# A change to a kernel

A Trainium2 kernel in Tile for eight cores. Each change is traced through the code before it is run; then its result is given, and at the end why.

## The inputs

From the reference program:

~~~python
kernel_name = 'mk_xattn_seq_d1_seqx_r4_d19f26'
~~~

The reference program's inputs, by name, type and shape, before any split over the cores:

~~~text
x: bfloat16 [32, 256, 256]
ctx_768: bfloat16 [32, 120, 192]
L0_xattn_wq1: bfloat16 [256, 1024]
L0_xattn_wk1: bfloat16 [256, 1024]
L0_xattn_wv1: bfloat16 [256, 1024]
L0_xattn_wo1: bfloat16 [1024, 256]
L0_xattn_bo1: bfloat16 [256]
L0_xattn_g1: bfloat16 [256]
L0_xattn_b1: bfloat16 [256]
L0_xattn_wq2: bfloat16 [256, 1024]
L0_xattn_wk2: bfloat16 [192, 1024]
L0_xattn_wv2: bfloat16 [192, 1024]
L0_xattn_wo2: bfloat16 [1024, 256]
L0_xattn_bo2: bfloat16 [256]
L0_xattn_g2: bfloat16 [256]
L0_xattn_b2: bfloat16 [256]
L0_xattn_w_ff1: bfloat16 [256, 2048]
L0_xattn_b_ff1: bfloat16 [2048]
L0_xattn_w_ff2: bfloat16 [1024, 256]
L0_xattn_b_ff2: bfloat16 [256]
L0_xattn_g3: bfloat16 [256]
L0_xattn_b3: bfloat16 [256]
~~~

## The kernel

This version passes the check below.

~~~python
import concourse.bass as bass
import concourse.tile as tile
from concourse import mybir
from concourse.libnrt import ArmIdentity, PhysicalAddress, get_dma_mask_from_physical, logical_to_physical_core_id
from concourse.masks import make_identity
BF = mybir.dt.bfloat16
F32 = mybir.dt.float32
I32 = mybir.dt.int32
ACT = mybir.ActivationFunctionType
ALU = mybir.AluOpType
AX = mybir.AxisListType
P = "L0_xattn_"
NB = 4
NV = 2
H = 16
SK2 = 120
EPS = 1e-5
SCALE = 64 ** -0.5
GROUPS = [list(range(8))]
PE = mybir.EngineType.PE
RLO, RHI = 2.0**-100, 2.0**100
WARM, WARM2 = 10, 1
ARMS = 512
def routes():
    table, incs = [], set()
    for k in range(ARMS):
        arm = ArmIdentity(k, n=ARMS)
        r = arm.logical % 8
        phys = logical_to_physical_core_id(arm.logical - r, arm.node_id_4, trn_type="TRN2")
        mask = get_dma_mask_from_physical(k % 128, phys)
        incs.add((r, bin(mask).count("1")))
        table.append((r, PhysicalAddress.from_phys(phys, node_id=arm.node_id_4), mask))
    assert len(incs) == 8, incs
    return table, sum(n for r, n in incs if r)
ROUTE, NSEND = routes()
ORDER = """
    L1.0// cT1/a/0 cT0/a/1 W//2 KF.2// KR.2/a/ KF.3// KR.3/a/ X1.0// pA//3 H1.0//0 KF.0// KR.0/a/ L1.1// KF.1// Q.0.0/a/2
    X1.1// Q.0.2/a/1 Q.0.3/a/3 K.0.0/a/0 Q.0.1/a/2 K.0.2/a/1 V.0.1.0/a/3 H1.1//0 K.0.1/a/2 KR.1/a/ Q.1.0/v/1 K.0.3/a/3
    L1.2// V.0.1.1/a/0 pB//2 S1.0.0// V.0.0.0/v/1 K.1.0/v/3 X1.2// Q.1.1/a/0 VF.1//21 VR.1/av/ S1.0.1// V.1.1.0/v/3
    A1.0.0//02 V.0.0.1/a/1 Q.1.3/a/3 VF.0//02 S1.0.2// L1.3// VR.0/vv/ H1.2//1 V.1.0.1/a/3 V.1.0.0/a/0 S1.0.3// K.1.2/v/2
    A1.0.1//31 K.2.0/a/0 V.1.1.1/v/2 A1.0.3//31 Q.1.2/a/0 X1.3// S1.1.0// Q.2.0/v/2 A1.0.2//30 C1.0// Q.2.3/a/1 K.2.1/a/2
    K.1.1/a/3 H1.3//1 S1.1.2// V.2.1.1/v/0 K.1.3/v/2 Q.2.1/a/3 Q.2.2/a/1 T1.0.0/va/02 S1.1.1// T1.0.1/vv/31 A1.1.0//02
    O1.0.0//3 S1.1.3// K.2.3/v/1 V.2.0.0/v/0 K.3.0/a/2 S1.2.0// A1.1.2//31 O1.0.1//0 A1.1.3//23 V.2.1.0/a/1 Q.3.0/a/0
    S1.2.1// X2.0// A1.1.1//12 C1.1// V.3.0.0/a/3 V.3.1.0/v/0 S1.3.0// T1.1.1/vv/12 A1.2.0//30 K.2.2/a/1 V.2.0.1/a/2
    H2.0//3 V.3.1.1/a/0 S1.2.2// T1.1.0/vv/12 Q.3.1/v/3 K.3.1/v/0 A1.2.1//12 S1.2.3// O1.1.0//3 K.3.2/a/0 A1.2.2//12
    A1.2.3//30 C1.2// S1.3.1// Q.3.2/v/1 A1.3.0//23 K.3.3/a/0 S1.3.2// T1.2.0/vv/12 Q.3.3/v/0 A1.3.1//31 O1.1.1//2
    S1.3.3// T1.2.1/vv/03 V.3.0.1/v/1 Q2.0.0/a/2 Q2.0.1/a/0 X2.1// A1.3.2//31 A1.3.3//20 C1.3// S2.0.0// H2.1//3 O1.2.0//1
    Q2.0.3/a/2 A2.0.0//03 O1.2.1//1 Q2.0.2/a/2 Q2.1.0/a/0 A2.0.1//31 S2.0.1// T1.3.1/vv/20 Q2.1.1/v/3 Q2.1.3/a/1 VF.2//20
    X2.2// VR.2/av/ T1.3.0/va/31 S2.1.0// H2.2//2 A2.0.3//03 O1.3.0//1 Q2.1.2/a/2 Q2.2.0/a/0 A2.0.2//31 C2.0// S2.1.1//
    A2.1.0//20 O1.3.1//3 T2.0.0/aa/12 A2.1.2//03 Q2.2.2/a/1 X2.3// Q2.2.1/a/2 Q2.2.3/a/0 A2.1.1//31 S2.2.0// A2.1.3//20
    C2.1// O2.0.0//3 T2.0.1/aa/12 T2.1.1/vv/03 S2.2.1// H2.3//1 A2.2.0//20 O2.0.1//3 Q2.3.0/a/1 Q2.3.1/a/2 A2.2.3//03
    VF.3//12 VR.3/av/ T2.1.0/va/03 S2.3.0// X3.0// A2.2.1//12 O2.1.0//0 Q2.3.2/a/3 Q2.3.3/a/1 A2.2.2//20 C2.2// O2.1.1//3
    T2.2.1/av/12 T2.2.0/av/03 S2.3.1// H3.0//1 X3.1// A2.3.0//20 O2.2.0//3 F.0.0//1 F.0.1//2 F.0.2//0 O2.2.1//3 F.0.3//1
    F.0.4//2 F.0.5//0 F.0.6//3 F.0.7//1 H3.1//2 Y.0.0//0 A2.3.2//31 F.1.0//2 F.1.1//0 X3.2// F.1.2//3 F.1.3//1 F.1.4//2
    F.1.5//0 F.1.6//3 H3.2//1 F.1.7//2 Y.0.1//0 A2.3.3//31 Y.1.0//2 A2.3.1//03 C2.3// F.2.0//1 F.2.1//2 F.2.2//0 F.2.3//3
    T2.3.0/av/12 F.2.4//0 T2.3.1/av/31 O2.3.0//2 O2.3.1//0 F.2.5//3 F.2.6//1 X3.3// F.2.7//2 Y.1.1//0 Y.2.0//3 H3.3//1
    Y.2.1//2 F.3.0//0 F.3.1//3 F.3.2//1 F.3.3//2 F.3.4//0 F.3.5//3 G.3.0.3//12 Y.3.0//0 G.3.1.3//31 Y.3.1//2
""".split()
def input_shard_spec():
    ax = ("core_a", "core_b", "hbm")
    return {"x": (ax, None, None), "ctx_768": (ax, None, None)}
def kernel(tc, ins, outs):
    nc = tc.nc
    x, ctxd, out = ins["x"], ins["ctx_768"], outs[0]
    W = {k[len(P):]: v for k, v in ins.items() if k.startswith(P)}
    import contextlib
    es = contextlib.ExitStack()
    with es:
        const = es.enter_context(tc.sbuf_pool(name="const", bufs=1))
        work = es.enter_context(tc.sbuf_pool(name="work", bufs=2))
        ps = es.enter_context(tc.psum_pool(name="ps", bufs=2))
        xs = const.tile([128, NB, 2, 256], BF, name="xs")
        rowsA = const.tile([4, 128], BF, name="rowsA")
        rowsB = const.tile([24, 128], BF, name="rowsB")
        ctx = const.tile([SK2, NB, 192], BF, name="ctx")
        wkv2_t = const.tile([128, 4096], BF, name="wkv2")
        wqk1_t = const.tile([128, 4096], BF, name="wqk1")
        def half(t, i):
            return t[:, i * 2048 : (i + 1) * 2048].rearrange("p (c n) -> p c n", c=2)
        wkv2 = {n: (wkv2_t[:, i * 1536 : i * 1536 + 1024], wkv2_t[:, i * 1536 + 1024 : i * 1536 + 1536]) for i, n in enumerate(["wk2", "wv2"])}
        wq1, wk1 = half(wqk1_t, 0), half(wqk1_t, 1)
        wvq_t = const.tile([128, 4096], BF, name="wvq")
        wv1, wq2 = half(wvq_t, 0), half(wvq_t, 1)
        v1_t = const.tile([128, NV * 2 * H * 65], BF, name="v1")
        v1_all = v1_t[:].rearrange("p (i t h d) -> p i t h d", i=NV, t=2, h=H)
        v1 = [v1_all[:, i] for i in range(NV)]
        Gs = [t[:, 0:4096].rearrange("p (r f) -> p r f", r=8) for t in (wkv2_t, wqk1_t, wvq_t, v1_t)]
        def load_x(b, e=nc.sync):
            e.dma_start(out=xs[:, b], in_=x[b].rearrange("(p t) d -> p t d", t=2))
        def load_to(dst, name, kp, e=nc.sync):
            e.dma_start(out=dst, in_=W[name][:, :].rearrange("(c p) n -> p c n", p=kp))
        def load_w(name, kp, kc, n):
            t = const.tile([kp, kc, n], BF, name=name)
            load_to(t[:], name, kp)
            return t
        def load_again():
            for n, t in (("wq1", wq1), ("wk1", wk1), ("wv1", wv1), ("wq2", wq2)):
                load_to(t, n, 128, nc.gpsimd)
            nc.vector.memset(v1_all[:, :, :, :, 64:65], 1.0)
        wz = const.tile([128, 256], BF, name="wz")
        nc.vector.memset(wz[:], 0.0)
        ident = const.tile([128, 128], BF, name="ident")
        make_identity(nc, ident[:])
        mhalf = const.tile([128, 2], F32, name="mhalf")
        nc.gpsimd.memset(mhalf[:], -0.5)
        ones = const.tile([128, 1], F32, name="ones")
        nc.gpsimd.memset(ones[:], 1.0)
        nc.sync.dma_start(out=ctx[:], in_=ctxd[:, :, :].flatten().rearrange("(p t d) -> p t d", t=NB, d=192))
        cT = const.tile([128, 2, NB * SK2], BF, name="cT")
        def load_kv2(n):
            full, rest = wkv2[n]
            nc.sync.dma_start(out=full[:, 0:512], in_=W[n][64:192, 0:512])
            nc.sync.dma_start(out=full[:, 512:1024], in_=W[n][0:128, 512:1024])
            nc.sync.dma_start(out=rest[0:64, :], in_=W[n][0:64, 0:512])
            nc.sync.dma_start(out=rest[64:128, :], in_=W[n][128:192, 512:1024])
        load_x(0, nc.scalar)
        load_kv2("wk2")
        for i, n in enumerate(["g1", "b1"]):
            nc.gpsimd.dma_start(out=rowsA[2 * i : 2 * i + 2, :], in_=W[n][:].rearrange("(c p) -> c p", p=128))
        load_to(wq1, "wq1", 128, nc.gpsimd)
        load_to(wk1, "wk1", 128, nc.gpsimd)
        load_x(1)
        load_to(wv1, "wv1", 128)
        load_kv2("wv2")
        for i, n in enumerate(["g2", "b2", "g3", "b3"]):
            nc.sync.dma_start(out=rowsB[2 * i : 2 * i + 2, :], in_=W[n][:].rearrange("(c p) -> c p", p=128))
        nc.sync.dma_start(out=rowsB[8:24, :], in_=W["b_ff1"][:].rearrange("(c p) -> c p", p=128))
        bvec = {}
        for n in ["bo1", "bo2", "b_ff2"]:
            t = const.tile([128, 256], BF, name="bc_" + n)
            nc.sync.dma_start(out=t[:], in_=W[n][:].unsqueeze(0).to_broadcast([128, 256]))
            bvec[n] = t
        load_x(2)
        load_x(3)
        wo1 = load_w("wo1", 128, 8, 256)
        load_to(wq2, "wq2", 128)
        wo2 = load_w("wo2", 128, 8, 256)
        wf1 = load_w("w_ff1", 128, 2, 2048)
        wf2 = load_w("w_ff2", 128, 8, 256)
        pcolA = const.tile([128, 4], F32, name="pcolA")
        pcolB = const.tile([128, 24], F32, name="pcolB")
        def pc(i):
            return pcolA[:, i : i + 1] if i < 4 else pcolB[:, i - 4 : i - 3]
        rall = const.tile([128, 2, NB, 8, 4], F32, name="rall")
        side = {"evac": "a", "banks": [], "ring": 3, "S": 1}
        def evac(o, i):
            if side["evac"] == "v":
                nc.vector.tensor_copy(o, i)
            else:
                nc.scalar.copy(o, i)
        def mm_tile(shape, dt, name):
            if side["banks"]:
                k = side["banks"].pop(0)
            else:
                k = side["ring"]
                side["ring"] = (k + 1) % 4
            return ps.tile(shape, dt, name=name, tag=f"mm{k}", bufs=1)
        def s_tile():
            side["S"] ^= 1
            return ps.tile([128, 2, 2, 256], F32, name="S", tag=f"S{side['S']}", bufs=1)
        v2 = const.tile([SK2, NB, H, 65], BF, name="v2")
        nc.vector.memset(v1_all[:, :, :, :, 64:65], 1.0)
        nc.vector.memset(v2[:, :, :, 64:65], 1.0)
        k2T = const.tile([128, 8, NB * SK2], BF, name="k2T")
        def u_warm(n):
            pw = mm_tile([128, 2, 256], F32, "pw")
            for k in range(n):
                nc.tensor.matmul(pw[:, k % 2, :], lhsT=wz[:, 0:128], rhs=wz[:], start=True, stop=True)
        def u_pcol(k):
            r, n = (rowsA, 4) if k == 0 else (rowsB, 24)
            pt = mm_tile([128, n], BF, "pt")
            nc.tensor.transpose(pt[:], r[:], ident[0:n, 0:n])
            nc.vector.tensor_copy(pcolA[:] if k == 0 else pcolB[:], pt[:])
        T = {}
        def ln_stats(src, key, t):
            if (key, "st") not in T:
                nb = 4 if key[0] == "h1" else 2
                T[key, "st"] = work.tile([128, 2, 6], F32, name="st", bufs=6)
                T[key, "mv"] = work.tile([128, 2, 2], F32, name="mv", bufs=6)
                T[key, "rs"] = work.tile([128, 2], F32, name="rs", bufs=6)
                T[key, "xn"] = work.tile([128, 2, 256], BF, name="xn" + key[0], bufs=nb)
            st, mv = T[key, "st"], T[key, "mv"]
            nc.vector.bn_stats(st[:, t, :], src[:, t, :])
            nc.vector.bn_aggr(mv[:, t, :], st[:, t, :])
        def ln_rstd(key):
            mv, rs = T[key, "mv"], T[key, "rs"]
            nc.gpsimd.tensor_scalar(rs[:], mv[:, :, 1], EPS, None, ALU.add)
            nc.gpsimd.tensor_tensor(rs[:], rs[:], mhalf[:], ALU.pow)
        def u_xn(src, key, bias=None):
            mv, rs, xn = T[key, "mv"], T[key, "rs"], T[key, "xn"]
            for t in range(2):
                nc.vector.tensor_scalar(xn[:, t, :], src[:, t, :], mv[:, t, 0:1], rs[:, t : t + 1], ALU.subtract, ALU.mult)
            if bias:
                nc.gpsimd.tensor_tensor(src[:], src[:], bvec[bias][:].unsqueeze(1).to_broadcast([128, 2, 256]), ALU.add)
        def u_hT(key, gi):
            xn = T[key, "xn"]
            tr = mm_tile([128, 2, 256], BF, "trh")
            for c in range(2):
                for t in range(2):
                    nc.tensor.transpose(tr[:, c, t * 128 : (t + 1) * 128], xn[:, t, c * 128 : (c + 1) * 128], ident[:])
            hT = work.tile([128, 2, 256], BF, name="hT", bufs=6)
            for c in range(2):
                nc.vector.tensor_scalar(
                    hT[:, c, :], tr[:, c, :], pc(4 * gi + c), pc(4 * gi + 2 + c), ALU.mult, ALU.add
                )
            T[key, "hT"] = hT
        def u_projT(w, hkey, okey, m2):
            hT = T[hkey, "hT"]
            if okey not in T:
                T[okey] = work.tile([128, 8, 256], BF, name=okey[0], bufs=2)
            o = T[okey]
            pm = mm_tile([128, 2, 256], F32, "pm")
            for mi in range(2):
                m = m2 * 2 + mi
                for c in range(2):
                    nc.tensor.matmul(pm[:, mi, :], lhsT=w[:, c, m * 128 : (m + 1) * 128], rhs=hT[:, c, :], start=c == 0, stop=c == 1)
            evac(o[:, m2 * 2 : m2 * 2 + 2, :], pm[:])
        def u_v1(b, t, hf):
            hT = T[("h1", b), "hT"]
            pm = mm_tile([128, 512], F32, "pv")
            for c in range(2):
                nc.tensor.matmul(pm[:], lhsT=hT[:, c, t * 128 : (t + 1) * 128], rhs=wv1[:, c, hf * 512 : (hf + 1) * 512], start=c == 0, stop=c == 1)
            evac(v1[b % NV][:, t, hf * 8 : hf * 8 + 8, 0:64], pm[:].rearrange("p (h d) -> p h d", d=64))
        def u_cT(c):
            tr = mm_tile([128, NB, SK2], BF, "trc")
            for t in range(NB):
                nc.tensor.transpose(tr[:, t, :], ctx[:, t, c * 64 : c * 64 + 128], ident[0:SK2, 0:SK2])
            evac(cT[:, c, :].rearrange("p (b t s) -> p t b s", b=NB, t=NB), tr[:].rearrange("p t (b s) -> p t b s", b=NB))
        def kv2_full(key, shapes, ops, w):
            if key[0] == "pk2":
                S = s_tile()
                T["S", *key] = S[:].rearrange("p i k n -> p i (k n)")[:, :, 0 : NB * SK2]
                T[key] = [T["S", *key][:, i] for i in range(2)]
            else:
                T[key] = [mm_tile(shapes, F32, key[0]) for _ in range(2)]
            for i, pm in enumerate(T[key]):
                lhsT, rhs = ops(w[0], cT[:, 1 - i, :], i * 512)
                nc.tensor.matmul(pm[:], lhsT=lhsT, rhs=rhs, start=True, stop=False)
        def kv2_rest(key, ops, w):
            for i, pm in enumerate(T[key]):
                rows = slice(i * 64, i * 64 + 64)
                lhsT, rhs = ops(w[1][rows], cT[rows, i, :], 0)
                nc.tensor.matmul(pm[:], lhsT=lhsT, rhs=rhs, start=False, stop=True)
            return T[key]
        def k2_ops(m):
            return lambda w, c, at: (w[:, at + m * 128 : at + (m + 1) * 128], c)
        def v2_ops(b):
            return lambda w, c, at: (c[:, b * SK2 : (b + 1) * SK2], w[:, at : at + 512])
        def u_k2f(m):
            kv2_full(("pk2", m), [128, NB * SK2], k2_ops(m), wkv2["wk2"])
        def u_k2r(m):
            kv2_rest(("pk2", m), k2_ops(m), wkv2["wk2"])
            evac(k2T[:].rearrange("p (i m) n -> p i m n", i=2)[:, :, m, :], T["S", "pk2", m])
        def u_v2f(b):
            kv2_full(("pv2", b), [SK2, 512], v2_ops(b), wkv2["wv2"])
        def u_v2r(b):
            engs = side["evac"]
            for hf, pm in enumerate(kv2_rest(("pv2", b), v2_ops(b), wkv2["wv2"])):
                side["evac"] = engs[hf % len(engs)]
                evac(v2[:, b, hf * 8 : hf * 8 + 8, 0:64], pm[:].rearrange("p (h d) -> p h d", d=64))
        def norm_pairs(Os, Osb, ai, b, j0):
            for k, O in enumerate(Os):
                nc.vector.reciprocal(rall[:, ai, b, j0 + k, :], O[:, :, 64])
            for k, O in enumerate(Os):
                j = j0 + k
                nc.vector.tensor_tensor(
                    Osb[:, :, j * 128 : (j + 1) * 128].rearrange("p t (h d) -> p h t d", h=2),
                    O[:, :, 0:64].rearrange("p (h t) d -> p h t d", h=2),
                    rall[:, ai, b, j, :].rearrange("p (h t) -> p h t", h=2).unsqueeze(3).to_broadcast([128, 2, 2, 64]),
                    ALU.mult,
                )
        def add_bias(src, n, key):
            t = work.tile([128, 2, 256], F32, name=key[0], bufs=2)
            nc.gpsimd.tensor_tensor(t[:], src, bvec[n][:].unsqueeze(1).to_broadcast([128, 2, 256]), ALU.add)
            T[key] = t
        def u_OT(okey, t):
            Osb = T[okey]
            trs = [mm_tile([128, 8, 64], BF, "tro") for _ in range(2)]
            for m in range(8):
                for r, tr in enumerate(trs):
                    rows = slice(r * 64, r * 64 + 64)
                    nc.tensor.transpose(tr[:, m, :], Osb[rows, t, m * 128 : (m + 1) * 128], ident[rows, rows])
            OT = work.tile([128, 8, 128], BF, name="OT", bufs=4)
            T[okey, "OT", t] = OT
            engs = side["evac"]
            for r, tr in enumerate(trs):
                side["evac"] = engs[r % len(engs)]
                evac(OT[:, :, r * 64 : r * 64 + 64], tr[:])
        def u_oproj(okey, wo, reskey, xkey, lnkey, t):
            OT = T[okey, "OT", t]
            if xkey not in T:
                T[xkey] = work.tile([128, 2, 256], F32, name=xkey[0], bufs=4)
            pm = mm_tile([128, 256], F32, "po")
            for m in range(8):
                nc.tensor.matmul(pm[:], lhsT=OT[:, m, :], rhs=wo[:, m, :], start=m == 0, stop=m == 7)
            xo = T[xkey]
            nc.vector.tensor_tensor(xo[:, t, :], pm[:], T[reskey][:, t, :], ALU.add)
            ln_stats(xo, lnkey, t)
            if t == 1:
                ln_rstd(lnkey)
        def S1(b, j):
            kT, qT = T["kT", b], T["qT", b]
            S = s_tile()
            for kt in range(2):
                for h in range(2):
                    hp = slice(h * 64, h * 64 + 64)
                    nc.tensor.matmul(S[:, h, kt, :], lhsT=kT[hp, j, kt * 128 : (kt + 1) * 128], rhs=qT[hp, j, :], start=True, stop=True)
            PT = work.tile([128, 2, 2, 256], BF, name="PT", bufs=8)
            nc.scalar.activation(PT[:], S[:], ACT.Exp, scale=SCALE)
            return PT
        def exact_rows(S, ncol, n):
            mx = work.tile([128, 2], F32, name="mx", bufs=2)
            nc.vector.tensor_reduce(mx[:, 0:ncol], S, AX.X, ALU.max)
            nc.vector.tensor_scalar(mx[:, 0:ncol], mx[:, 0:ncol], -SCALE, None, ALU.mult)
            Pq = work.tile([128, 2, 256], BF, name="Pq", bufs=2)
            for i in range(ncol):
                nc.scalar.activation(Pq[:, i, 0:n], S[:, i, :], ACT.Exp, bias=mx[:, i : i + 1], scale=SCALE)
            return Pq
        def S1_exact(b, j):
            kT, qT = T["kT", b], T["qT", b]
            PT = work.tile([128, 2, 2, 256], BF, name="PT", bufs=8)
            for h in range(2):
                hp = slice(h * 64, h * 64 + 64)
                S = s_tile()
                for qt in range(2):
                    nc.tensor.matmul(S[:, 0, qt, :], lhsT=qT[hp, j, qt * 128 : (qt + 1) * 128], rhs=kT[hp, j, :], start=True, stop=True)
                Pq = exact_rows(S[:, 0], 2, 256)
                tr = mm_tile([128, 2, 256], BF, "trp")
                for qt in range(2):
                    for kt in range(2):
                        nc.tensor.transpose(tr[:, kt, qt * 128 : (qt + 1) * 128], Pq[:, qt, kt * 128 : (kt + 1) * 128], ident[:])
                nc.vector.tensor_copy(PT[:, h], tr[:])
            return PT
        def S2_exact(b, j2):
            qT = T["q2T", b]
            PT = work.tile([128, 2, 2, 256], BF, name="PT", bufs=8)
            for jj in range(2):
                j = j2 * 2 + jj
                for h in range(2):
                    hp = slice(h * 64, h * 64 + 64)
                    S = s_tile()
                    for qt in range(2):
                        nc.tensor.matmul(
                            S[:, 0, qt, 0:SK2],
                            lhsT=qT[hp, j, qt * 128 : (qt + 1) * 128],
                            rhs=k2T[hp, j, b * SK2 : (b + 1) * SK2],
                            start=True,
                            stop=True,
                        )
                    Pq = exact_rows(S[:, 0, :, 0:SK2], 2, SK2)
                    tr = mm_tile([128, 2, 256], BF, "trp")
                    for qt in range(2):
                        nc.tensor.transpose(tr[0:SK2, 0, qt * 128 : (qt + 1) * 128], Pq[:, qt, 0:SK2], ident[:])
                    nc.vector.tensor_copy(PT[0:SK2, h, jj, :], tr[0:SK2, 0, :])
            return PT
        def AV1(b, j, PT):
            if ("O1", b) not in T:
                T["O1", b] = work.tile([128, 2, 1024], BF, name="Osb", bufs=4)
            v = v1[b % NV]
            O = mm_tile([128, 4, 65], F32, "O")
            for h in range(2):
                for qt in range(2):
                    for kt in range(2):
                        nc.tensor.matmul(
                            O[:, h * 2 + qt, :], lhsT=PT[:, h, kt, qt * 128 : (qt + 1) * 128], rhs=v[:, kt, 2 * j + h, :], start=kt == 0, stop=kt == 1
                        )
            return O
        def S2(b, j2):
            qT = T["q2T", b]
            S = s_tile()
            for jj in range(2):
                j = j2 * 2 + jj
                for h in range(2):
                    hp = slice(h * 64, h * 64 + 64)
                    nc.tensor.matmul(S[0:SK2, h, jj, :], lhsT=k2T[hp, j, b * SK2 : (b + 1) * SK2], rhs=qT[hp, j, :], start=True, stop=True)
            PT = work.tile([128, 2, 2, 256], BF, name="PT", bufs=8)
            nc.scalar.activation(PT[0:SK2], S[0:SK2], ACT.Exp, scale=SCALE)
            return PT
        def AV2(b, j, PT):
            if ("O2", b) not in T:
                T["O2", b] = work.tile([128, 2, 1024], BF, name="Osb", bufs=4)
            O = mm_tile([128, 4, 65], F32, "O")
            for h in range(2):
                for qt in range(2):
                    nc.tensor.matmul(
                        O[:, h * 2 + qt, :], lhsT=PT[0:SK2, h, j % 2, qt * 128 : (qt + 1) * 128], rhs=v2[:, b, 2 * j + h, :], start=True, stop=True
                    )
            return O
        def u_ff1(b, m):
            hT = T[("h3", b), "hT"]
            if ("at", b) not in T:
                T["at", b] = work.tile([128, 8, 256], BF, name="at", bufs=2)
            at = T["at", b]
            pm = mm_tile([128, 2, 256], F32, "pf")
            for gi in (1, 0):
                for c in range(2):
                    nc.tensor.matmul(
                        pm[:, gi, :], lhsT=wf1[:, c, gi * 1024 + m * 128 : gi * 1024 + (m + 1) * 128], rhs=hT[:, c, :], start=c == 0, stop=c == 1
                    )
            ge = work.tile([128, 256], BF, name="ge", bufs=3)
            nc.scalar.activation(ge[:], pm[:, 1, :], ACT.Gelu, bias=pc(20 + m))
            nc.vector.scalar_tensor_tensor(at[:, m, :], pm[:, 0, :], pc(12 + m), ge[:], ALU.add, ALU.mult)
        def u_ff1_half(b, t, p):
            hT = T[("h3", b), "hT"]
            if ("at", b) not in T:
                T["at", b] = work.tile([128, 8, 256], BF, name="at", bufs=2)
            at = T["at", b]
            q = slice(t * 128, t * 128 + 128)
            pms = []
            for i in range(2):
                m = 2 * p + i
                pm = mm_tile([128, 2, 128], F32, "pg")
                pms.append(pm)
                for gi in (1, 0):
                    for c in range(2):
                        nc.tensor.matmul(
                            pm[:, gi, :], lhsT=wf1[:, c, gi * 1024 + m * 128 : gi * 1024 + (m + 1) * 128], rhs=hT[:, c, q], start=c == 0, stop=c == 1
                        )
            for i, pm in enumerate(pms):
                m = 2 * p + i
                ge = work.tile([128, 128], BF, name="geh", bufs=6)
                nc.scalar.activation(ge[:], pm[:, 1, :], ACT.Gelu, bias=pc(20 + m))
                nc.vector.scalar_tensor_tensor(at[:, m, q], pm[:, 0, :], pc(12 + m), ge[:], ALU.add, ALU.mult)
        def u_ff2(b, t):
            at = T["at", b]
            if ("y", b) not in T:
                T["y", b] = work.tile([128, 512], BF, name="y", bufs=4)
            pm = mm_tile([128, 256], F32, "py")
            for m in range(8):
                nc.tensor.matmul(pm[:], lhsT=at[:, m, t * 128 : (t + 1) * 128], rhs=wf2[:, m, :], start=m == 0, stop=m == 7)
            nc.vector.tensor_tensor(T["y", b][:, t * 256 : (t + 1) * 256], pm[:], T["x2", b][:, t, :], ALU.add)
        def send(cc, k, b, gi, lo, hi):
            G, y, recv, sent = Gs[gi][:, :, lo:hi], T["y", b][:, lo:hi], cc.sems[k], cc.sems[-1]
            for arm in tc.SwitchCoreId([mybir.EngineType.Pool], n=ARMS):
                r, dst, mask = ROUTE[int(arm)]
                if r == 0:
                    cc.wait_inc(recv, NSEND, acquire=[G], block_collective=k == 2 * NB)
                    continue
                cc.remote_dma(G[:, r], y, remote_sem=recv, pid=dst.pnc, routing_id=dst.rid, dma_engine_mask=mask, local_sem=sent)
                if k == 2 * NB:
                    ys = [T["y", i][:] for i in range(NB)]
                    cc.wait_inc(sent, k * bin(mask).count("1"), acquire_for_writing=ys, block_collective=True)
        def store_own(b, gi, lo, hi):
            o = out[:, :, :].rearrange("(r b) (p t) d -> b r p (t d)", b=NB, t=2)[b, 0]
            nc.sync.dma_start(out=o[:, lo:hi], in_=T["y", b][:, lo:hi])
        def store(b, gi, lo, hi):
            o = out[:, :, :].rearrange("(r b) (p t) d -> b p r (t d)", b=NB, t=2)[b]
            nc.sync.dma_start(out=o[:, 1:, lo:hi], in_=Gs[gi][:, 1:, lo:hi])
        flag = const.tile([1, 1], I32, name="flag")
        least = const.tile([1, 1], F32, name="least")
        ok = const.tile([128, 3, 32], F32, name="ok")
        nc.gpsimd.memset(ok[:, 0, :], 1.0)
        fall = const.tile([128, 8, 32], F32, name="fall")
        def u_ok(ai, b):
            r = rall[:, ai, b].rearrange("p j c -> p (j c)")
            nc.gpsimd.tensor_scalar(ok[:, 1, :], r, RLO, None, ALU.is_ge)
            nc.gpsimd.tensor_scalar(ok[:, 2, :], r, RHI, None, ALU.is_le)
            for i in (1, 2):
                nc.gpsimd.tensor_tensor(ok[:, 0, :], ok[:, 0, :], ok[:, i, :], ALU.mult)
        def send_flag(cc):
            recv = cc.sems[0]
            inc = cc.remote_dma_broadcast_einops(fall[:], ok[:, 0, :], remote_sem=recv, repeat="R p f -> S p R f")
            cc.wait_inc(recv, inc, acquire=[fall[:]])
        def u_flag():
            for n in (4, 2, 1):
                nc.gpsimd.tensor_tensor(fall[:, 0:n], fall[:, 0:n], fall[:, n : 2 * n], ALU.mult)
        def u_flag2():
            pm = mm_tile([1, 32], F32, "pflag")
            nc.tensor.matmul(pm[:], lhsT=ones[:], rhs=fall[:, 0, :], start=True, stop=True)
            nc.vector.tensor_reduce(least[:], pm[:], AX.X, ALU.min)
            nc.vector.tensor_scalar(flag[:], least[:], -1.0, 128.0, ALU.mult, ALU.add)
        def exact_again():
            T.clear()
            load_again()
            for b in range(NB):
                for u in ["L1", "X1", "H1"] + [f"{p}.{m}" for p in ("Q", "K") for m in range(4)] + [f"V.{t}.{h}" for t in range(2) for h in range(2)]:
                    U[with_batch(u, b)]()
                for p in range(4):
                    for j in (2 * p, 2 * p + 1):
                        T["P1", b, j] = S1_exact(b, j)
                    a1(b, p)
                for u in ["T1.0", "T1.1", "O1.0", "O1.1", "X2", "H2"] + [f"Q2.{m}" for m in range(4)]:
                    U[with_batch(u, b)]()
                for p in range(4):
                    T["P2", b, p] = S2_exact(b, p)
                    a2(b, p)
                for u in ["T2.0", "T2.1", "O2.0", "O2.1", "X3", "H3"] + [f"F.{m}" for m in range(8)] + ["Y.0", "Y.1"]:
                    U[with_batch(u, b)]()
                G = Gs[0]
                with tc.collective(replica_groups=GROUPS, shared_outs=[G], sems=1) as cc:
                    (recv,) = cc.sems
                    inc = cc.remote_dma_broadcast_einops(G, T["y", b][:], remote_sem=recv, repeat="R p f -> S p R f")
                    cc.wait_inc(recv, inc, acquire=[G])
                nc.gpsimd.dma_start(out=out[:, :, :].rearrange("(r b) (p t) d -> b p r (t d)", b=NB, t=2)[b], in_=G)
        def l1(b):
            for t in range(2):
                ln_stats(xs[:, b], ("h1", b), t)
            ln_rstd(("h1", b))
        def s1(b, g):
            for j in (2 * g, 2 * g + 1):
                T["P1", b, j] = S1(b, j)
        def s2(b, g):
            for j2 in (2 * g, 2 * g + 1):
                T["P2", b, j2] = S2(b, j2)
        def a1(b, p):
            if p == 0:
                add_bias(xs[:, b], "bo1", ("res1", b))
            Os = [AV1(b, j, T["P1", b, j]) for j in (2 * p, 2 * p + 1)]
            norm_pairs(Os, T["O1", b], 0, b, 2 * p)
        def a2(b, p):
            Os = [AV2(b, j, T["P2", b, p]) for j in (2 * p, 2 * p + 1)]
            norm_pairs(Os, T["O2", b], 1, b, 2 * p)
        unchecked = {(ai, b) for ai in range(2) for b in range(NB)}
        def check(ai, b):
            if (ai, b) in unchecked:
                unchecked.remove((ai, b))
                u_ok(ai, b)
        U = {"W": lambda: u_warm(WARM2), "cT0": lambda: u_cT(0), "cT1": lambda: u_cT(1), "pA": lambda: u_pcol(0), "pB": lambda: u_pcol(1)}
        def unit(name, f, *args):
            U[name] = lambda: f(*args)
        for m in range(8):
            if m < 4:
                unit(f"KF.{m}", u_k2f, m)
                unit(f"KR.{m}", u_k2r, m)
        for b in range(NB):
            unit(f"L1.{b}", l1, b)
            for ai in range(2):
                unit(f"C{ai + 1}.{b}", check, ai, b)
            unit(f"X1.{b}", u_xn, xs[:, b], ("h1", b))
            U[f"X2.{b}"] = lambda b=b: u_xn(T["x1", b], ("h2", b), "bo2")
            U[f"X3.{b}"] = lambda b=b: u_xn(T["x2", b], ("h3", b), "b_ff2")
            for i in range(3):
                unit(f"H{i + 1}.{b}", u_hT, (f"h{i + 1}", b), i)
            for m in range(4):
                unit(f"Q.{b}.{m}", u_projT, wq1, ("h1", b), ("qT", b), m)
                unit(f"K.{b}.{m}", u_projT, wk1, ("h1", b), ("kT", b), m)
                unit(f"Q2.{b}.{m}", u_projT, wq2, ("h2", b), ("q2T", b), m)
                unit(f"S1.{b}.{m}", s1, b, m)
            for t in range(2):
                unit(f"S2.{b}.{t}", s2, b, t)
                for hf in range(2):
                    unit(f"V.{b}.{t}.{hf}", u_v1, b, t, hf)
                unit(f"T1.{b}.{t}", u_OT, ("O1", b), t)
                unit(f"T2.{b}.{t}", u_OT, ("O2", b), t)
                unit(f"O1.{b}.{t}", u_oproj, ("O1", b), wo1, ("res1", b), ("x1", b), ("h2", b), t)
                unit(f"O2.{b}.{t}", u_oproj, ("O2", b), wo2, ("x1", b), ("x2", b), ("h3", b), t)
                unit(f"Y.{b}.{t}", u_ff2, b, t)
                for p in range(4):
                    unit(f"G.{b}.{t}.{p}", u_ff1_half, b, t, p)
            unit(f"VF.{b}", u_v2f, b)
            unit(f"VR.{b}", u_v2r, b)
            for p in range(4):
                unit(f"A1.{b}.{p}", a1, b, p)
                unit(f"A2.{b}.{p}", a2, b, p)
            for m in range(8):
                unit(f"F.{b}.{m}", u_ff1, b, m)
        def with_batch(u, b):
            p, *rest = u.split(".")
            return ".".join([p, str(b), *rest])
        names = [u.split("/")[0] for u in ORDER]
        attention_done = max(i for i, u in enumerate(names) if u[:2] in ("A1", "A2"))
        half_f = [i for i, u in enumerate(names) if u[0] == "G"]
        ys = [i for i, u in enumerate(names) if u[0] == "Y"]
        turns = [names[i].split(".")[1] for i in ys if names[i].endswith(".1")]
        pieces, sent = [], 0
        with tc.manual_schedule(engines={PE, mybir.EngineType.Activation, mybir.EngineType.DVE, mybir.EngineType.Pool, mybir.EngineType.SP}), contextlib.ExitStack() as exchange:
            cc = None
            u_warm(WARM)
            for i, u in enumerate(ORDER):
                _, evacs, banks = u.split("/")
                side["evac"], side["banks"] = evacs or "a", [int(k) for k in banks]
                if names[i] == f"F.{turns[2]}.0":
                    u_flag()
                U[names[i]]()
                if i == attention_done:
                    for ai, b in sorted(unchecked):
                        check(ai, b)
                    cc = exchange.enter_context(
                        tc.collective(replica_groups=GROUPS, shared_outs=[fall[:], *Gs], sems=2 * NB + 2, alternate_barrier_sems=True)
                    )
                    send_flag(cc)
                if u[0] == "Y":
                    _, b, t = names[i].split(".")
                    pieces.append((int(b), turns.index(b), int(t) * 256, int(t) * 256 + 256))
                if cc:
                    for piece in pieces[sent:]:
                        sent += 1
                        send(cc, sent, *piece)
            u_flag2()
            for arm in tc.SwitchCoreId([mybir.EngineType.SP], n=ARMS):
                if ROUTE[int(arm)][0] == 0:
                    for piece in pieces[:-2]:
                        store_own(*piece)
                        store(*piece)
                    for piece in pieces[-2:]:
                        store_own(*piece)
                    for piece in pieces[-2:]:
                        store(*piece)
            bad = nc.values_load(flag[0:1, 0:1], skip_runtime_bounds_check_because="a count of partitions", min_val=0, max_val=128)
        side["evac"] = "a"
        with tc.If(bad > 0):
            exact_again()
~~~

## The check

Each version is built for the chip and then run in the instruction-level simulator with its race detector on. The run must end, and the outputs must be finite and agree with the reference within bounds. A version can fail by a data race, a semaphore race, a deadlock, NaN or inf, wrong values, a read of memory that it has not written, or a refusal by the build. The simulator fills memory that was never written with NaN and refuses most reads of bytes that still belong to an earlier tile. Tile gives a tile its slot at its first write; tiles of one tag take their slots in the order in which the code first writes them, while other ready work may be reordered; a deadlock over slots is found when the kernel is built.

## Change 1, to the kernel above

~~~diff
--- before.py
+++ after.py
@@ -34,27 +34,28 @@
     return table, sum(n for r, n in incs if r)
 ROUTE, NSEND = routes()
 ORDER = """
-    L1.0// cT1/a/0 cT0/a/1 W//2 KF.2// KR.2/a/ KF.3// KR.3/a/ X1.0// pA//3 H1.0//0 KF.0// KR.0/a/ L1.1// KF.1// Q.0.0/a/2
-    X1.1// Q.0.2/a/1 Q.0.3/a/3 K.0.0/a/0 Q.0.1/a/2 K.0.2/a/1 V.0.1.0/a/3 H1.1//0 K.0.1/a/2 KR.1/a/ Q.1.0/v/1 K.0.3/a/3
-    L1.2// V.0.1.1/a/0 pB//2 S1.0.0// V.0.0.0/v/1 K.1.0/v/3 X1.2// Q.1.1/a/0 VF.1//21 VR.1/av/ S1.0.1// V.1.1.0/v/3
-    A1.0.0//02 V.0.0.1/a/1 Q.1.3/a/3 VF.0//02 S1.0.2// L1.3// VR.0/vv/ H1.2//1 V.1.0.1/a/3 V.1.0.0/a/0 S1.0.3// K.1.2/v/2
-    A1.0.1//31 K.2.0/a/0 V.1.1.1/v/2 A1.0.3//31 Q.1.2/a/0 X1.3// S1.1.0// Q.2.0/v/2 A1.0.2//30 C1.0// Q.2.3/a/1 K.2.1/a/2
-    K.1.1/a/3 H1.3//1 S1.1.2// V.2.1.1/v/0 K.1.3/v/2 Q.2.1/a/3 Q.2.2/a/1 T1.0.0/va/02 S1.1.1// T1.0.1/vv/31 A1.1.0//02
-    O1.0.0//3 S1.1.3// K.2.3/v/1 V.2.0.0/v/0 K.3.0/a/2 S1.2.0// A1.1.2//31 O1.0.1//0 A1.1.3//23 V.2.1.0/a/1 Q.3.0/a/0
-    S1.2.1// X2.0// A1.1.1//12 C1.1// V.3.0.0/a/3 V.3.1.0/v/0 S1.3.0// T1.1.1/vv/12 A1.2.0//30 K.2.2/a/1 V.2.0.1/a/2
-    H2.0//3 V.3.1.1/a/0 S1.2.2// T1.1.0/vv/12 Q.3.1/v/3 K.3.1/v/0 A1.2.1//12 S1.2.3// O1.1.0//3 K.3.2/a/0 A1.2.2//12
-    A1.2.3//30 C1.2// S1.3.1// Q.3.2/v/1 A1.3.0//23 K.3.3/a/0 S1.3.2// T1.2.0/vv/12 Q.3.3/v/0 A1.3.1//31 O1.1.1//2
-    S1.3.3// T1.2.1/vv/03 V.3.0.1/v/1 Q2.0.0/a/2 Q2.0.1/a/0 X2.1// A1.3.2//31 A1.3.3//20 C1.3// S2.0.0// H2.1//3 O1.2.0//1
-    Q2.0.3/a/2 A2.0.0//03 O1.2.1//1 Q2.0.2/a/2 Q2.1.0/a/0 A2.0.1//31 S2.0.1// T1.3.1/vv/20 Q2.1.1/v/3 Q2.1.3/a/1 VF.2//20
-    X2.2// VR.2/av/ T1.3.0/va/31 S2.1.0// H2.2//2 A2.0.3//03 O1.3.0//1 Q2.1.2/a/2 Q2.2.0/a/0 A2.0.2//31 C2.0// S2.1.1//
-    A2.1.0//20 O1.3.1//3 T2.0.0/aa/12 A2.1.2//03 Q2.2.2/a/1 X2.3// Q2.2.1/a/2 Q2.2.3/a/0 A2.1.1//31 S2.2.0// A2.1.3//20
-    C2.1// O2.0.0//3 T2.0.1/aa/12 T2.1.1/vv/03 S2.2.1// H2.3//1 A2.2.0//20 O2.0.1//3 Q2.3.0/a/1 Q2.3.1/a/2 A2.2.3//03
-    VF.3//12 VR.3/av/ T2.1.0/va/03 S2.3.0// X3.0// A2.2.1//12 O2.1.0//0 Q2.3.2/a/3 Q2.3.3/a/1 A2.2.2//20 C2.2// O2.1.1//3
-    T2.2.1/av/12 T2.2.0/av/03 S2.3.1// H3.0//1 X3.1// A2.3.0//20 O2.2.0//3 F.0.0//1 F.0.1//2 F.0.2//0 O2.2.1//3 F.0.3//1
-    F.0.4//2 F.0.5//0 F.0.6//3 F.0.7//1 H3.1//2 Y.0.0//0 A2.3.2//31 F.1.0//2 F.1.1//0 X3.2// F.1.2//3 F.1.3//1 F.1.4//2
-    F.1.5//0 F.1.6//3 H3.2//1 F.1.7//2 Y.0.1//0 A2.3.3//31 Y.1.0//2 A2.3.1//03 C2.3// F.2.0//1 F.2.1//2 F.2.2//0 F.2.3//3
-    T2.3.0/av/12 F.2.4//0 T2.3.1/av/31 O2.3.0//2 O2.3.1//0 F.2.5//3 F.2.6//1 X3.3// F.2.7//2 Y.1.1//0 Y.2.0//3 H3.3//1
-    Y.2.1//2 F.3.0//0 F.3.1//3 F.3.2//1 F.3.3//2 F.3.4//0 F.3.5//3 G.3.0.3//12 Y.3.0//0 G.3.1.3//31 Y.3.1//2
+    L1.0// cT1/a/0 cT0/a/1 W//2 pA//3 KF.0// KR.0/a/ KF.1// X1.0// KR.1/a/ H1.0//0 KF.2// KR.2/a/ KF.3// L1.1// Q.0.0/a/2
+    Q.0.3/a/1 KR.3/a/ K.0.0/v/3 K.0.3/a/0 K.0.2/a/2 X1.1// Q.0.2/a/1 Q.0.1/a/3 V.0.1.0/a/0 H1.1//2 S1.0.0// K.0.1/v/1
+    V.0.1.1/v/3 L1.3// Q.1.0/a/0 S1.0.3// K.1.0/v/2 V.0.0.0/v/1 pB//3 Q.1.2/a/0 L1.2// S1.0.1// V.1.0.0/v/2 VF.3//13
+    Q.1.3/a/0 VR.3/av/ S1.0.2// V.0.0.1/v/2 A1.0.0//01 X1.2// K.1.2/a/3 V.1.1.1/a/2 Q.1.1/a/0 A1.0.1//13 S1.1.0// H1.2//2
+    A1.0.3//01 V.1.1.0/a/3 K.2.0/a/2 S1.1.2// K.1.1/v/0 A1.0.2//13 X1.3// V.1.0.1/a/2 Q.2.0/a/0 S1.1.1// T1.0.1/vv/12
+    Q.2.3/v/3 K.1.3/v/0 A1.1.0//12 V.2.1.1/a/3 S1.1.3// T1.0.0/vv/01 V.2.1.0/v/3 V.2.0.0/v/2 H1.3//0 VF.2//13 VR.2/av/
+    S1.2.0// K.2.1/v/2 K.2.2/v/0 K.2.3/a/1 Q.3.0/a/3 A1.1.3//20 O1.0.0//1 A1.1.2//32 K.3.0/a/0 S1.2.3// A1.1.1//10
+    Q.2.2/a/3 O1.0.1//2 Q.2.1/a/1 V.2.0.1/a/0 A1.2.0//32 Q.3.3/a/1 S1.2.1// T1.1.0/vv/03 K.3.2/v/2 V.3.1.0/v/1
+    T1.1.1/av/03 S1.2.2// X2.0// A1.2.3//21 V.3.0.0/a/0 O1.1.0//3 H2.0//2 A1.2.2//10 S1.3.0// O1.1.1//3 Q.3.1/a/2
+    A1.2.1//10 X2.1// K.3.1/a/3 K.3.3/a/2 A1.3.0//10 S1.3.1// C1.0// Q2.0.0/v/3 Q.3.2/v/2 V.3.0.1/a/1 T1.2.1/va/03
+    S1.3.3// T1.2.0/vv/21 V.3.1.1/v/0 A1.3.1//32 Q2.0.1/a/1 H2.1//0 S1.3.2// A1.3.3//31 O1.2.0//2 VF.0//03 VR.0/av/
+    S2.0.0// A1.3.2//12 O1.2.1//0 Q2.1.0/a/3 Q2.0.2/a/1 A2.0.0//20 Q2.0.3/a/3 Q2.1.3/a/1 Q2.1.1/a/2 X2.2// A2.0.1//03
+    S2.0.1// T1.3.0/vv/12 Q2.1.2/v/0 H2.2//3 VF.1//12 VR.1/av/ S2.1.0// A2.0.3//03 O1.3.0//1 T1.3.1/aa/20 A2.1.0//31
+    S2.1.1// A2.0.2//20 O1.3.1//3 Q2.2.0/a/1 A2.1.1//20 Q2.2.1/a/3 Q2.2.2/a/1 A2.1.2//23 Q2.2.3/a/0 X2.3// T2.0.1/av/12
+    T2.0.0/va/30 S2.2.0// A2.1.3//12 H2.3//3 O2.0.0//0 T2.1.0/aa/12 S2.2.1// A2.2.0//30 O2.0.1//1 C1.3// Q2.3.0/a/2
+    A2.2.2//30 O2.1.0//1 Q2.3.1/a/2 T2.1.1/va/30 X3.0// Q2.3.2/a/1 Q2.3.3/a/2 A2.2.3//30 S2.3.0// A2.2.1//12 H3.0//3
+    O2.1.1//0 T2.2.0/aa/12 S2.3.1// T2.2.1/vv/30 A2.3.0//12 O2.2.0//3 A2.3.1//01 X3.1// F.0.0//2 F.0.1//3 F.0.2//0
+    O2.2.1//1 F.0.3//2 F.0.4//3 C2.1// H3.1//0 C2.2// F.0.5//1 F.0.6//2 F.0.7//3 F.1.0//0 Y.0.0//1 A2.3.3//23 C1.2//
+    F.1.1//0 Y.0.1//1 A2.3.2//23 F.1.2//0 C1.1// F.1.3//1 T2.3.0/av/23 X3.2// F.1.4//0 F.1.5//1 O2.3.0//2 T2.3.1/aa/30
+    F.1.6//1 H3.2//2 F.1.7//3 O2.3.1//0 Y.1.0//1 F.2.0//2 F.2.1//3 F.2.2//0 C2.0// X3.3// F.2.3//1 F.2.4//2 Y.1.1//3
+    H3.3//0 F.2.5//1 F.2.6//2 F.2.7//3 F.3.0//0 F.3.1//1 Y.2.0//2 G.3.0.3//30 F.3.2//1 C2.3// F.3.3//2 F.3.4//3 F.3.5//0
+    Y.2.1//1 Y.3.0//2 G.3.1.3//30 Y.3.1//1
 """.split()
 def input_shard_spec():
     ax = ("core_a", "core_b", "hbm")
@@ -207,7 +208,7 @@
         def u_projT(w, hkey, okey, m2):
             hT = T[hkey, "hT"]
             if okey not in T:
-                T[okey] = work.tile([128, 8, 256], BF, name=okey[0], bufs=2)
+                T[okey] = work.tile([128, 8, 256], BF, name=okey[0], bufs=3)
             o = T[okey]
             pm = mm_tile([128, 2, 256], F32, "pm")
             for mi in range(2):
@@ -312,7 +313,7 @@
             mx = work.tile([128, 2], F32, name="mx", bufs=2)
             nc.vector.tensor_reduce(mx[:, 0:ncol], S, AX.X, ALU.max)
             nc.vector.tensor_scalar(mx[:, 0:ncol], mx[:, 0:ncol], -SCALE, None, ALU.mult)
-            Pq = work.tile([128, 2, 256], BF, name="Pq", bufs=2)
+            Pq = work.tile([128, 2, 256], BF, name="Pq", bufs=1)
             for i in range(ncol):
                 nc.scalar.activation(Pq[:, i, 0:n], S[:, i, :], ACT.Exp, bias=mx[:, i : i + 1], scale=SCALE)
             return Pq
~~~

### Trace

1. Hunks.
 - `ORDER` is replaced. It touches every unit's issue order, its evacuation engine and its banks `mm0` to `mm3`, the order of first writes of work tags, and when `C`, `Y` and the collective occur.
 - `u_projT` goes from `bufs=2` to `bufs=3` for tags `qT`, `kT` and `q2T`.
 - `Pq` goes from `bufs=2` to `bufs=1`, used only in `exact_again`.

2. Space. A `qT` slot is 8*256*2 = 4096 bytes, so three tags add 12288, and `Pq` gives back 1024. Totals per partition, small tiles rounded to 32 bytes:
 - const: `xs` 4096, rows 512, `ctx` 1536, `wkv2`/`wqk1`/`wvq` 24576, `v1` 8320, `wz` 512, `ident` 256, `mhalf` and `ones` 64, `cT` 1920, `bvec` 1536, `wo1`+`wo2`+`wf1`+`wf2` 20480, `pcol` 128, `rall` 1024, `v2` 8320, `k2T` 7680, `flag` and `least` 64, `ok` 384, `fall` 1024. Sum 82432.
 - work: `st`/`mv`/`rs` 768, `xn` tags 8192, `hT` 6144, projections 36864, `res1` 4096, `OT` 8192, `x1`+`x2` 16384, `PT` 16384, `mx` 64, `Pq` 1024, `Osb` 16384, `ge` 1536, `geh` 1536, `at` 8192, `y` 4096. Sum 129856.
 - Together 212288. The Trainium skill's SBUF page gives about 208 KiB usable; of about 212,800 bytes this leaves about 500. With `Pq` at two slots the sum would be 213312, over the limit, so the third hunk is what makes it fit. A temporary inside `make_identity` is not printed.

3. `Pq` with one slot. Could the second `Pq` wait on itself? In `S1_exact` each `exact_rows` is followed by the transposes that read that `Pq` before the next call; `S2_exact` does the same. No two are live together, so one slot suffices.

4. Is a projection read before it is written? `S1.b.g` reads j = 2g, 2g+1, made by `Q.b.g` and `K.b.g`. First: `S1.0.0` follows `Q.0.0` and `K.0.0/v/3`. Tight: `S1.0.1` follows `K.0.1/v/1`; `S1.1.1` follows `K.1.1/v/0`; `S1.1.3` follows `K.1.3/v/0`. Last: `S1.3.2` follows `Q.3.2/v/2` and `K.3.2/v/2`. `S2.b.g` needs `Q2.b.2g` and `Q2.b.2g+1`: `S2.0.1` follows `Q2.0.2` and `Q2.0.3`; `S2.2.1` follows `Q2.2.3/a/0`; `S2.3.1` follows `Q2.3.3/a/2`. All `KR` units precede `S2.0.0`.

5. `v1[b % NV]` is a raw shared tile, so a misplaced `V` would give wrong values. `A1.0` runs 0, 1, 3, 2; `V.2.1.1` comes after `A1.0.2` and `A1.1.0`. `A1.1` runs 0, 3, 2, 1; the first `V.3` is `V.3.1.0`, after `A1.1.1//10`. For readers, `A1.2.0` follows `V.2.0.1`, the last of batch 2. `A1.3.0` precedes `V.3.0.1` and `V.3.1.1`, which looks wrong; but p = 0 reads heads 0 to 3, all in hf 0, from `V.3.0.0` and `V.3.1.0`, both earlier. `A1.3.3` and `A1.3.2` follow all four. Correct order throughout.

6. Slots, assuming strict rotation, the harsher case.
 - `PT`, 8: `S1.0.0`, `S1.0.3`, `S1.0.1`, `S1.0.2` fill all eight before `A1.0.0`. `S1.1.0` takes `S1.0.0`'s slots after `A1.0.0`; `S1.1.2` those of `S1.0.3` after `A1.0.3`; `S1.1.3` those of `S1.0.2` after `A1.0.2`. Middle: `S1.2.3` follows `A1.1.2`; `S1.3.1` follows `A1.2.3`; `S2.1.1` follows `A1.3.2`. Last: `S2.3.1` follows `A2.1.2` and `A2.1.3`.
 - `OT`, 4: `T1.2.1` follows `O1.0.1`; `T2.1.1` follows `O1.3.1`; `T2.2.0` follows `O2.0.1`; `T2.3.1` follows `O2.1.1`.
 - `res1`, 2: `A1.2.0` follows `O1.0.1`; `A1.3.0` follows `O1.1.1`.
 - `hT`, 6: `H2.2` reuses `H1.0`, `H3.1` reuses `H1.3`, `H3.3` reuses `H2.1`; all readers are earlier.
 - `xnh2`: `X2.2` follows `H2.0`; `xnh3`: `X3.3` follows `H3.1`. `L1.3` before `L1.2` only permutes `st`, `mv`, `rs`; the seventh use is `O1.2.0`, after `X1.0`.
 - `at`, 2: `F.2.0` follows `Y.0.1`; `F.3.0` follows `Y.1.1`. `Osb`: `A2.3.0` follows `T1.3.1`.
 - Third `qT`/`kT`/`q2T` slot: the fourth batch reuses batch 0, whose `S` units are past.
 No slot waits for a later instruction.

7. PSUM banks held across units. `VF.3//13` is held over `Q.1.3/a/0`, a different bank, until `VR.3`. `VF.2`, `VF.0`, `VF.1` are followed directly by their `VR`. Every `A`, `T` and `G` unit names two distinct banks. `KF.3` holds tag `S1` over `Q.0.0`, `Q.0.3`, which take no S tile; `KR.3` precedes `S1.0.0`. `KF.2` takes `S0` after `KR.0`. No cycle.

8. Chain through the layers. `pA` precedes `H1.0`; `pB` precedes `H2.0`. `ln_rstd` runs when t == 1: each `O1.b.0` precedes `O1.b.1`, then `X2.b`; `O2.3.0`, `O2.3.1`, `X3.3`, `H3.3`, `F.3.0` likewise. Every `T` follows all four `A` of its batch: `T1.2.1` after `A1.2.1`, `T2.1.0` after `A2.1.3`, `T2.3.0` after `A2.3.2`. `VR.b` precedes `A2.b.0`. `Y.3.0` has `F.3.0` to `F.3.5` and `G.3.0.3`; `Y.3.1` follows `G.3.1.3`.

9. Exchange. The last attention unit is `A2.3.2`. `Q2`, `VF`/`VR` and `A1` are all over by then, so the four `Gs` aliases are idle when `shared_outs` is entered. `C1.0`, `C1.3`, `C2.1`, `C2.2`, `C1.2` each follow their four normalisations; the loop checks the remaining (0,1), (1,0), (1,3), and later `C` units do nothing because of `unchecked`. `turns` is 0, 1, 2, 3, so `u_flag` precedes `F.2.0`, after `send_flag`. Pieces 1 and 2 go at once, up to k = 8, within ten semaphores. A non-root core sends without waiting for the root's pieces, so Pool work behind the root's waits cannot form a ring.

10. Weighing. No order, slot, bank or alias fault was found. The riskiest access is the `V.3` write into `v1[1]`, closed by `A1.1.1//10` standing ahead of `V.3.1.0/v/1`. The remaining risk is the margin of about 500 bytes, which an unseen allocation could use up; the cut to `Pq` is what brings the total under the limit. The forecast is a pass.

Verdict before the run: it passes the check (chance of passing: 90 in 100).

### Result

The version passed the check.

## Why change 1 passed

A near version deadlocked:

~~~text
concourse.bass_interp.DeadlockException: Deadlock detected!
Tile x1_1606 (needed by I-1616, InstTensorTensor from kernel.py::298) is waiting for a slot of tag 'x1' (without tag= or offset=, a tile's tag is its name) of pool 'work' (bufs=3); all of that tag's slots are held by x1_1073, x1_1383, x1_821.
Tile O_1650 (needed by I-1651, InstMatmult from kernel.py::386) is waiting for a slot of tag 'mm1' of pool 'ps' (bufs=1); all of that tag's slots are held by po_1607.
If the tiles on a line above must be live at the same time, raise bufs= for their tag or give some of them another tag.
[cut]
~~~

From that version to this one:

~~~diff
--- before.py
+++ after.py
@@ -291,5 +291,5 @@
             OT = T[okey, "OT", t]
             if xkey not in T:
-                T[xkey] = work.tile([128, 2, 256], F32, name=xkey[0], bufs={"x1": 3, "x2": 4}[xkey[0]])
+                T[xkey] = work.tile([128, 2, 256], F32, name=xkey[0], bufs=4)
             pm = mm_tile([128, 256], F32, "po")
             for m in range(8):
@@ -314,5 +314,5 @@
             nc.vector.tensor_reduce(mx[:, 0:ncol], S, AX.X, ALU.max)
             nc.vector.tensor_scalar(mx[:, 0:ncol], mx[:, 0:ncol], -SCALE, None, ALU.mult)
-            Pq = work.tile([128, 2, 256], BF, name="Pq", bufs=2)
+            Pq = work.tile([128, 2, 256], BF, name="Pq", bufs=1)
             for i in range(ncol):
                 nc.scalar.activation(Pq[:, i, 0:n], S[:, i, :], ACT.Exp, bias=mx[:, i : i + 1], scale=SCALE)
~~~

Four `x1` tiles are live at once, and that is where the near version broke. `ORDER` has `O1.3.0//1` ahead of `O2.0.0//0` and `O2.0.1//1`, and `O2.b` reads `T[reskey][:, t, :]` with reskey `("x1", b)`, so batch 0's tile is still needed when batch 3's is first written. `bufs=4` gives each of the four batches its own slot.

The near version had three. Its message shows `x1_1606`, needed by an `InstTensorTensor`, waiting while three `x1` tiles hold every slot; counted from the hunk header, line 298 is the residual add in `u_oproj`, and with three earlier `x1` tiles and bank 1 it is that of `O1.3.0`, so the holders are batches 0 to 2. That add also frees bank 1: `po_1607` holds `mm1`, and `O_1650`, likely the second tile of `A2.1.0//31`, waits for it. `O2.0.1`, which would free a slot, stands later in the manual order. The rule, a slot frees only after its tile's last access, is Tile's; the message shows only that all three slots were still held.

The fourth slot needs room. Three projection tags grow by 12288 bytes; with `Pq` at two slots the total is 213312, above 212992 (the Trainium skill's approximate usable size). `Pq` at one makes 212288. One is enough because each `Pq` is transposed before the next `exact_rows`. The version with `x1` at four and `Pq` at two: not run.

On a chip. No chip run of this version is shown, and a pass in the simulator leaves that open.

The trace in hindsight. The forecast was right. Step 2 decided half of it: its sums recount to 82432, 129856 and 212288, and by that count the third hunk brings the total under the limit; the limit is approximate, and no run shown tests that `Pq` at two would not fit. Step 6 leaves a gap: it ends "No slot waits for a later instruction", true here, but its list omits `x1`, the tag on which the near version locked. Step 2 counted `x1`+`x2` as 16384, eight slots of 2048, without asking how many must be live. The build's success settles the doubt about `make_identity`, whose allocation is not printed. Step 10's riskiest access, `v1[1]`, is sound, yet it is not what the near run tests.

To carry over. When a reordering or larger `bufs=` forces slots to be traded within SBUF, count for every tag, residual tiles included, how many tiles are written before the first one's last reader in the manual order, and test each traded tag against that count.
